# A change to a kernel

A Trainium2 kernel in raw Bass. Each change is traced through the code before it is run; then its result is given, and at the end why.

## The inputs

The reference program's inputs, by name, type and shape:

~~~text
L0_attn_x: float32 [4, 512, 128]
L0_attn_qkv_w: float32 [384, 128]
L0_attn_qkv_b: float32 [384]
L0_attn_proj_w: float32 [128, 128]
L0_attn_proj_b: float32 [128]
L0_ffn_w_gate: int32 [384, 128]
L0_ffn_w_up: int32 [384, 128]
L0_ffn_w_down: int32 [128, 384]
L1_attn_Wq: float32 [128, 128]
L1_attn_bq: float32 [128]
L1_attn_Wk: float32 [128, 128]
L1_attn_bk: float32 [128]
L1_attn_Wv: float32 [128, 128]
L1_attn_bv: float32 [128]
L1_attn_Wo: float32 [128, 128]
L1_attn_bo: float32 [128]
L1_attn_src_blocks: int32 [3]
L1_attn_tgt_blocks: int32 [3]
L1_ffn_gate_w: float32 [8, 128]
L1_ffn_gate_proj_w: float32 [8, 256, 128]
L1_ffn_up_proj_w: float32 [8, 256, 128]
L1_ffn_down_proj_w: float32 [8, 128, 256]
~~~

## The kernel

This version passes the check below. Parts that the changes do not touch are left out, as marked.

~~~python
from contextlib import ExitStack
import concourse.bass as bass
from concourse import mybir
F32 = mybir.dt.float32
BF16 = mybir.dt.bfloat16
I32 = mybir.dt.int32
ALU = mybir.AluOpType
ACT = mybir.ActivationFunctionType
AX_X = mybir.AxisListType.X
P = 128
EPS = 1e-5
MASKED = -1e30
def build(nc, x, qkv_wT, qkv_b, proj_wT, proj_b, wg_T, wu_T, wd_T, Wq_T, bq, Wk_T, bk, Wv_T, bv, Wo_T, bo,
          src_blocks, tgt_blocks, router_T, eg_T, eu_T, ed_T, out):
    B, S, D = x.shape
    H, HD = 16, 8
    NT = S // P
    G = 4
    STEPS = H // G
    HID = wg_T.shape[1]
    HB = HID // P
    E, EH = eg_T.shape[1], eg_T.shape[2]
    EB = EH // P
    T = B * S
    CAP = int(1.25 * T / E)
    NB = S // 64
    SLOT = 64
    ROWS = 96
    M_ROW, MASK_ROW = 48, 64
    QSCALE = HD ** -0.5
    NSRC = src_blocks.shape[0]
    x_mid = nc.dram_tensor("x_mid", (B, S, D), F32, kind="Internal").ap()
    v_bounce = nc.dram_tensor("v_bounce", (S, D), F32, kind="Internal").ap()
    with ExitStack() as ctx:
        def sb(name, shape, dt=F32):
            return ctx.enter_context(nc.sbuf_tensor(name, shape, dt))
        def sem(name):
            return ctx.enter_context(nc.semaphore(name))
# ... lines 39 to 85 left out
        QO = sb("QO", [ROWS, H, S], BF16)
        KO = sb("KO", [ROWS, H, S], BF16)
        Vp = sb("Vp", [P, NT, H, 32])
        PT = sb("PT", [P, 4, 2, S])
# ... lines 90 to 109 left out
        ps = ctx.enter_context(nc.psum_tensor("ps", [P, 8, 512], F32))
        def ps_bf(bank):
            return ps[:, bank, :].bitcast(BF16)
        MX_BANK, PV_BANK, SIDE_BANK = 4, 6, 7
        ROUTER_BANK, FIRST_MX_BANK = 3, 6
        K_BANK = 0
        LOGIT_BANK = 5
# ... lines 117 to 140 left out
        N_LOAD = 16 * len(loads)
        N_FIRST = 16 * len(first_loads)
        def first_setup_sync(sp):
            for dst, src in first_loads:
                sp.dma_start(dst, src).then_inc(first_loaded, 16)
        def setup_sync(sp):
            for dst, src in loads:
                sp.dma_start(dst, src).then_inc(loaded, 16)
        def first_setup_pool(pool):
            pool.memset(zero_b[:], 0.0).then_inc(zeros, 1)
            pool.memset(eps_t[:], EPS).then_inc(zeros, 1)
            pool.memset(neg_half[:], -0.5).then_inc(zeros, 1)
            pool.wait_ge(zeros, N_ZERO)
            for n, t in enumerate((ident, ident_bf)):
                pool.memset(t[:], 0.0).then_inc(consts, 1)
                pool.wait_ge(consts, 2 * n + 1)
                pool.affine_select(out=t[:], in_=t[:], compare_op=ALU.not_equal, fill=1.0, base=0,
                                   pattern=[[-1, P]], channel_multiplier=1).then_inc(consts, 1)
# ... lines 159 to 189 left out
        N_ZERO, N_IDENT, N_CONST, N_CLEARED = 3, 4, 14, 6
        def scale_q(eng, layer):
            eng.tensor_scalar(w_qkv[layer][:, 0:D], w_qkv[layer][:, 0:D], QSCALE, None, ALU.mult)
            return eng.tensor_scalar(b_qkv[layer][:, 0:D], b_qkv[layer][:, 0:D], QSCALE, None, ALU.mult)
        def first_setup_vector(dve):
            dve.wait_ge(first_loaded, N_FIRST)
            scale_q(dve, 0).then_inc(first_ready, 1)
            dve.wait_ge(first_ready, 1)
            dve.memset(KO[64:96], 0.0).then_inc(operands_cleared, 1)
        def setup_scalar(act):
            act.wait_ge(zeros, N_ZERO)
            act.copy(QO[64:96], zero_b[64:96].unsqueeze(2).to_broadcast([32, H, S])).then_inc(operands_cleared, 1)
        def setup_vector(dve):
            n = [0]
            def link(ins):
                n[0] += 1
                ins.then_inc(dve_setup, 1)
                dve.wait_ge(dve_setup, n[0])
# ... lines 208 to 229 left out
        def dequantize(pool):
            pool.wait_ge(loaded, N_LOAD)
            for n_w, (i, f) in enumerate(((wg_i, wg), (wu_i, wu), (wd_i, wd))):
                pool.tensor_copy(f[:], i[:]).then_inc(pool_setup, 1)
                pool.wait_ge(pool_setup, n_w + 1)
                pool.tensor_scalar(f[:], f[:], 1.0 / 127.0, None, ALU.mult)
            scale_q(pool, 1).then_inc(ready, 1)
# ... lines 237 to 290 left out
        EXPS = 2 * NT
        M_DMAS = 3
        V_DMAS = 16 * NT * STEPS
        MAXES = NT * G
        def head(s, g):
            return G * s + g
        def max_bank(s, i):
            return (FIRST_MX_BANK if s < 2 else MX_BANK) + i % 2
        def qkv_bank(n, t):
            return t if n is FIRST else SIDE_BANK
        def operand_bank(n, side, j):
            if j < 2:
                return MX_BANK + side
            return K_BANK if side == 1 and n.beside == 0 else ROUTER_BANK
        def turned_max_bank(s):
            return ROUTER_BANK if s == 0 else SIDE_BANK
        def gate_ups(L):
            return HB if L == 0 else E * EB
        def gate_up_weights(L, n):
            if L == 0:
                return wg[:, n * P:(n + 1) * P], wu[:, n * P:(n + 1) * P]
            e, i = n // EB, n % EB
            return eg[:, e, i * P:(i + 1) * P], eu[:, e, i * P:(i + 1) * P]
        def gu_bank(m):
            return m % 3
        class Unit:
            def __init__(self, L, b, beside=None):
                self.L, self.b, self.u = L, b, B * L + b
                self.beside = L if beside is None else beside
        FIRST = Unit(0, 0)
        def load_x(sp, n):
            if n.L == 1:
                sp.wait_ge(stored, 16 * n.b + 32)
            src = (x if n.L == 0 else x_mid)[n.b]
            sp.dma_start(x_next[:], src.rearrange("(t p) d -> p t d", p=P)).then_inc(x_loaded, 16)
        def max_rows_in(sp, w, s):
            sp.wait_ge(mT_ready, STEPS * w.u + s + 1)
            for i in range(3):
                sp.dma_start(QO[M_ROW + i:M_ROW + i + 1, G * s:G * s + G, :],
                             mT[G * i:G * i + G, s % 2, :]).then_inc(m_rows, 16)
        def place_values_1(sp, n):
            sp.wait_ge(pv_done, NT * STEPS * n.u)
            sp.wait_ge(qkv_read, NT * n.u + NT)
            sp.dma_start(v_bounce.rearrange("(t p) d -> p t d", p=P), v_nat[:]).then_inc(v_stored, 16)
            sp.wait_ge(v_stored, 16 * n.b + 16)
            v_pos = v_bounce.rearrange("(h k t) (c d) -> k (t c) h d", h=H, k=NT, c=H)
            for k in range(NT):
                for s in range(STEPS):
                    heads, c = slice(G * s, G * s + G), s % 2
                    sp.dma_start(Vp[:, k, heads, HD * c:HD * c + HD], v_pos[k][:, heads, :]).then_inc(v_loaded, 16)
        def store_x(sp, w):
            sp.wait_ge(unit_done, w.u + 2)
            dst = (x_mid if w.L == 0 else out)[w.b]
            sp.dma_start(dst.rearrange("(t p) d -> p t d", p=P), x_out[:]).then_inc(stored, 16)
        def sync_unit(sp, w, n):
            if n is not None:
                sp.wait_ge(x_taken, 2 * w.u + 2)
                load_x(sp, n)
            for s in range(1, STEPS):
                max_rows_in(sp, w, s)
            if n is not None and n.L == 1:
                place_values_1(sp, n)
            if n is not None:
                max_rows_in(sp, n, 0)
            store_x(sp, w)
        def reciprocal_deviation(pool, n):
            pool.wait_ge(mv_ready, n.u + 1)
            pool.tensor_tensor(var_eps[:], mv[:, :, 1], eps_t[:], ALU.add).then_inc(rstd_ready, 1)
            pool.wait_ge(rstd_ready, 2 * n.u + 1)
            pool.tensor_tensor(rstd[:], var_eps[:], neg_half[:], ALU.pow).then_inc(rstd_ready, 1)
        def take_x(pool, w):
            pool.wait_ge(unit_done, w.u + 1)
            pool.tensor_tensor(pool_taker[:, 0], eps_t[:], eps_t[:], ALU.add)
            pool.tensor_tensor(x_in[:], x_next[:], b_proj[w.L][:].unsqueeze(1).to_broadcast([P, NT, D]),
                               ALU.add).then_inc(x_taken, 1)
            pool.tensor_copy(xnT[:], xnT_next[:]).then_inc(x_taken, 1)
        def fill_slots(pool, n):
            pool.wait_ge(p3_ready, n.u + 1)
            pool.tensor_tensor(pool_taker[:, 1], eps_t[:], eps_t[:], ALU.add)
            slot_copy(pool, n, 2, 0).then_inc(R_ready, 1)
        def place_values_0(pool, n):
            if n is not FIRST:
                pool.wait_ge(pv_done, NT * STEPS * n.u)
                pool.tensor_tensor(pool_taker[:, 4], eps_t[:], eps_t[:], ALU.add)
            for c in range(2):
                src = v_nat[:].rearrange("p t (a c g d) -> p c (t a) g d", a=2, c=2, g=G)[:, c]
                dst = Vp[:].rearrange("p t (a c g) f -> p c (t a) g f", c=2, g=G)[:, c, :, :, HD * c:HD * c + HD]
                pool.tensor_copy(dst, src).then_inc(v_placed, 1)
        def pool_unit(pool, w, n):
            take_x(pool, w)
            if n is not None:
                reciprocal_deviation(pool, n)
                fill_slots(pool, n)
                if n.L == 0:
                    place_values_0(pool, n)
        def xnT_mms(pe, n):
            pe.wait_ge(xn_ready, n.u + 1)
            for t in range(NT):
                last = pe.transpose(ps[:, SIDE_BANK, t * P:(t + 1) * P], xn[:, t, :], ident[:])
            last.then_inc(xnT_ps, 1)
        def qkv_mm(pe, n, t):
            if t == 0:
                pe.wait_ge(xnT_ready, n.u + 1)
            elif n is not FIRST:
                pe.wait_ge(qkv_read, NT * n.u + t)
            pe.matmul(ps[:, qkv_bank(n, t), 0:3 * D], xnT_next[:, t * P:(t + 1) * P], w_qkv[n.L][:],
                      start=True, stop=True).then_inc(qkv_ps, 1)
        def operand_transposes(pe, n, side, j):
            ps_done, copied, other, R = ((q_ps, q_copied, k_copied, Rq), (k_ps, k_copied, q_copied, Rk))[side]
            bank = operand_bank(n, side, j)
            if (side, j) == (0, 0):
                pe.wait_ge(R1_ready, 5 * n.u + 5)
                pe.wait_ge(R_ready, n.u + 1)
            if j == 1 or (j == 3 and n.beside == 0):
                pe.wait_ge(copied, 8 * n.u + 2 * j)
            elif j >= 2 and (side, j) != (0, 2) and n.beside == 1:
                pe.wait_ge(other, 8 * n.u + (2 * j + 2 if side == 1 else 2 * j))
            Rv = R[:].rearrange("p (t h) s -> p t (h s)", t=NT)
            for i in range(2 * NT):
                t, c = (i % NT, G * j + 2 * (i // NT)) if n.L == 0 else (j, 2 * i)
                last = pe.transpose(ps_bf(bank)[:, i * P:(i + 1) * P], Rv[:, t, c * SLOT:(c + 2) * SLOT], ident_bf[:])
            last.then_inc(ps_done, 1)
        def max_mm(pe, w, s, i):
            qt, g = i // G, i % G
            if s == 0 and i == 0:
                if w.L == 1:
                    pe.wait_ge(rows_in, 16)
                pe.wait_ge(q_copied, 8 * w.u + 4)
                pe.wait_ge(k_copied, 8 * w.u + 4)
            if s == 2 and i == 0:
                pe.wait_ge(q_copied, 8 * w.u + 8)
                pe.wait_ge(k_copied, 8 * w.u + 8)
            if s > 0 or i >= 2:
                pe.wait_ge(max_read, MAXES * (STEPS * w.u + s) + i - 1)
            h = head(s, g)
            pe.matmul(ps[:, max_bank(s, i), :], QO[:, h, qt * P:(qt + 1) * P], KO[:, h, :],
                      start=True, stop=True).then_inc(max_ps, 1)
        def max_transposes(pe, w, s):
            pe.wait_ge(m_split, STEPS * w.u + s + 1)
            if s == 0:
                pe.wait_ge(k_copied, 8 * w.u + 8)
            for t in range(NT):
                last = pe.transpose(ps_bf(turned_max_bank(s))[0:3 * G, t * P:(t + 1) * P],
                                    mp[:, s % 2, t].rearrange("p i g -> p (i g)"), ident_bf[:])
            last.then_inc(mT_ps, 1)
        def score_mm(pe, w, s, k, g):
            i = 2 * k + g // 2
            if g % 2 == 0 and (s > 0 or i >= 2):
                pe.wait_ge(exp_done, EXPS * (STEPS * w.u + s) + i - 1)
            h = head(s, g)
            mm = pe.matmul(ps[:, 2 * (i % 2) + g % 2, :], KO[:, h, k * P:(k + 1) * P], QO[:, h, :],
                           start=True, stop=True)
            if g % 2 == 1:
                mm.then_inc(st_ps, 1)
        def value_mms(pe, w, s, k):
            pe.wait_ge(exp_done, EXPS * (STEPS * w.u + s) + 2 * k + 2)
            if s == 2 and k == 0:
                pe.wait_ge(o_copied, 2 * w.u + 1)
            if s == 0 and k == 0:
                if w.L == 0:
                    pe.wait_ge(v_placed, 2 * w.u + 2)
                else:
                    pe.wait_ge(v_loaded, V_DMAS * (w.b + 1))
            for g in range(G):
                last = pe.matmul(ps[32 * g:32 * g + 32, PV_BANK, :], Vp[:, k, head(s, g), :],
                                 PT[:, (2 * k + g // 2) % 4, g % 2, :],
                                 start=(s % 2 == 0 and k == 0), stop=(s % 2 == 1 and k == NT - 1))
            last.then_inc(pv_done, 1)
        def gate_up(pe, w, i, between=None):
            L, NG = w.L, gate_ups(w.L)
            for m, weight, done in ((2 * i, gate_up_weights(L, i)[0], gate_ps), (2 * i + 1, gate_up_weights(L, i)[1], up_ps)):
                before = m - 3
                if before >= 0:
                    pe.wait_ge((h_ready if before % 2 else silu_done)[L], NG * w.b + before // 2 + 1)
                pe.matmul(ps[:, gu_bank(m), :], weight, xnT[:], start=True, stop=True).then_inc(done[L], 1)
                if between is not None and m % 2 == 0:
                    between()
        def out_transposes(pe, w):
            for t in range(NT):
                for a in range(2):
                    c0 = ((t % 2) * 2 + a) * P
                    last = pe.transpose(ps[:, 4 + t // 2, c0:c0 + P], o_sb[:, a, t * P:(t + 1) * P], ident[:])
            last.then_inc(oT_ps, 1)
        def normalized_transposes(pe, w):
            pe.wait_ge(on_ready, w.u + 1)
            for t in range(NT):
                last = pe.transpose(ps[:, 4, t * P:(t + 1) * P], o_nat[:, t, :], ident[:])
            last.then_inc(onT_ps, 1)
        def out_mms_0(pe, w):
            pe.wait_ge(onT_ready, w.u + 1)
            pe.wait_ge(h_ready[0], HB * w.b + HB)
            for t in range(NT):
                tok = slice(t * P, (t + 1) * P)
                pe.matmul(ps[:, 5, tok], o_T[:, tok], w_proj[0][:], start=True, stop=False)
                for i in range(HB):
                    last = pe.matmul(ps[:, 5, tok], hT[:, 0, i, tok], wd[:, i, :], start=False, stop=(i == HB - 1))
                if t == NT - 1:
                    last.then_inc(y_ps[0], 1)
                yield t
        def out_mms_1(pe, w):
            pe.wait_ge(onT_ready, w.u + 1)
            for t in range(NT):
                tok = slice(t * P, (t + 1) * P)
                last = pe.matmul(ps[:, 5, tok], o_T[:, tok], w_proj[1][:], start=True, stop=True)
            last.then_inc(y_ps[1], 1)
        def router_mms(pe, w):
            pe.wait_ge(x_taken, 2 * w.u + 2)
            pe.wait_ge(max_read, MAXES * (STEPS * w.u + STEPS))
            for t in range(NT):
                last = pe.matmul(ps[:, LOGIT_BANK, t * E:(t + 1) * E], xnT[:, t * P:(t + 1) * P], w_router[:],
                                 start=True, stop=True)
            last.then_inc(logit_ps, 1)
        def rank_mms(pe, w):
            pe.wait_ge(oh_ready, w.b + 1)
            oh2 = oh[:].rearrange("p t k e -> p (t k e)")
            n_oh = NT * 2 * E
            pe.matmul(ps[:, ROUTER_BANK, 64:64 + n_oh], tri[:], oh2, start=True, stop=True)
            pe.matmul(ps[:, ROUTER_BANK, 128:128 + n_oh], ones_bf[:], oh2,
                      start=True, stop=True).then_inc(rank_ps, 1)
        def expert_out(pe, w, e):
            pe.wait_ge(h_ready[1], E * EB * w.b + (e + 1) * EB)
            if e >= 1:
                pe.wait_ge(y_read, E * w.b + e)
            for t in range(NT):
                tok = slice(t * P, (t + 1) * P)
                for i in range(EB):
                    last = pe.matmul(ps[:, 4 + e % 2, tok], hT[:, e % 2, i, tok], ed[:, e, i, :],
                                     start=(i == 0), stop=(i == EB - 1))
            last.then_inc(y_ps[1], 1)
        TURNS = ((0, 1), (1, 0), (2, 0))
        def side_mms(pe, w, n, s, k):
            if (w.L, s, k) == (1, 2, 0):
                router_mms(pe, w)
            if (s, k) in TURNS:
                if n is not None and s == 1:
                    pe.wait_ge(xnT_ready, n.u + 1)
                if n is not None and s == 2:
                    pe.wait_ge(qkv_read, NT * n.u + 3)
                max_transposes(pe, w, s + 1)
            if n is not None:
                if (s, k) == (0, 3):
                    pe.wait_ge(mT_ready, STEPS * w.u + 2)
                    xnT_mms(pe, n)
                tiles = {(1, 1): 0, (1, 2): 1, (1, 3): 2, (2, 1): 3}
                if (s, k) in tiles:
                    if k == 1:
                        pe.wait_ge(mT_ready, STEPS * w.u + s + 2)
                    qkv_mm(pe, n, tiles[s, k])
                if (s, k) in ((3, 2), (3, 3)):
                    if (w.L, k) == (1, 2):
                        pe.wait_ge(lg_ready, w.b + 1)
                    for side in range(2):
                        operand_transposes(pe, n, side, k - 2)
        def first_maxima(pe, n, i):
            if n is not None:
                max_mm(pe, n, i // MAXES, i % MAXES)
                if i == (MAXES + 4 if n.beside == 0 else 2 * MAXES - 4):
                    max_transposes(pe, n, 0)
        def first_scores(pe, n):
            if n is not None:
                pe.wait_ge(mT_ready, STEPS * n.u + 1)
                pe.wait_ge(m_rows, 16 * M_DMAS * (STEPS * n.u + 1))
                for g in range(G):
                    score_mm(pe, n, 0, 0, g)
        ROUTE_LINKS = 34
        def tensor_unit(pe, w, n):
            for s in range(STEPS):
                if s > 0:
                    pe.wait_ge(m_rows, 16 * M_DMAS * (STEPS * w.u + s + 1))
                for k in range(NT):
                    if (s, k) == (0, 0):
                        pe.wait_ge(max_read, MAXES * (STEPS * w.u + 2))
                        pe.wait_ge(unit_done, w.u + 1)
                    for g in range(G):
                        if s + 2 < STEPS:
                            max_mm(pe, w, s + 2, G * k + g)
                        if (s, k) != (0, 0):
                            score_mm(pe, w, s, k, g)
                    side_mms(pe, w, n, s, k)
                    if k > 0:
                        value_mms(pe, w, s, k - 1)
                value_mms(pe, w, s, NT - 1)
            def operands(side, j):
                if n is not None:
                    operand_transposes(pe, n, side, j)
            def maxima(a, z):
                for i in range(a, z):
                    first_maxima(pe, n, i)
            pe.wait_ge(x_taken, 2 * w.u + 2)
            pe.wait_ge(ready, 1)
            gate_up(pe, w, 0)
            if w.L == 1:
                rank_mms(pe, w)
            gate_up(pe, w, 1)
            pe.wait_ge(o_copied, 2 * w.u + 2)
            maxima(0, 2)
            out_transposes(pe, w)
            if w.L == 0:
                maxima(2, 4)
                gate_up(pe, w, 2, lambda: maxima(4, 5))
                operands(0, 2)
                maxima(5, 7)
                pe.wait_ge(h_ready[0], HB * w.b + 2)
                operands(1, 2)
                maxima(7, 9)
                normalized_transposes(pe, w)
                maxima(9, 12)
                operands(0, 3)
                maxima(12, 14)
                operands(1, 3)
                maxima(14, 17)
                for t in out_mms_0(pe, w):
                    maxima(17 + 2 * t, 19 + 2 * t)
                maxima(25, 29)
                first_scores(pe, n)
                maxima(29, 32)
            else:
                maxima(2, 4)
                gate_up(pe, w, 2)
                maxima(4, 6)
                normalized_transposes(pe, w)
                gate_up(pe, w, 3)
                maxima(6, 8)
                out_mms_1(pe, w)
                for e in range(E):
                    if e == E - 1:
                        pe.wait_ge(h_ready[1], E * EB * (w.b + 1))
                        first_scores(pe, n)
                    expert_out(pe, w, e)
                    if e + 2 < E:
                        at = 8 + 4 * e
                        gate_up(pe, w, (e + 2) * EB)
                        maxima(at, at + 2)
                        gate_up(pe, w, (e + 2) * EB + 1)
                        if e == 0:
                            pe.wait_ge(route_chain, ROUTE_LINKS * (w.b + 1))
                        if e < 4:
                            operands(e % 2, 2 + e // 2)
                        maxima(at + 2, at + 4)
        def xnT_copy(act, n):
            act.wait_ge(xnT_ps, n.u + 1)
            act.copy(xnT_next[:], ps[:, SIDE_BANK, :]).then_inc(xnT_ready, 1)
        def operand_copies(copy, wait, n, side, j):
            ps_done, copied, buf = ((q_ps, q_copied, QO), (k_ps, k_copied, KO))[side]
            bank = operand_bank(n, side, j)
            wait(ps_done, 4 * n.u + j + 1)
            for r in range(2):
                src = ps_bf(bank)[SLOT * r:SLOT * r + SLOT, :]
                heads = buf[0:SLOT, G * j:G * j + G]
                if n.L == 0:
                    src, dst = src.rearrange("p (i n) -> p i n", i=2), heads[:, r:G:2, :]
                else:
                    src = src.rearrange("p (i n) -> p i n", n=P)
                    dst = heads.rearrange("p h (t c) -> p c (h t)", c=H)[:, r:H:2, :]
                copy(dst, src).then_inc(copied, 1)
        def maxima_copy(act, w, s):
            act.wait_ge(mT_ps, STEPS * w.u + s + 1)
            act.copy(mT[:, s % 2, :], ps_bf(turned_max_bank(s))[0:3 * G, 0:S]).then_inc(mT_ready, 1)
        def exponential(act, w, s, i):
            act.wait_ge(st_ps, EXPS * (STEPS * w.u + s) + i + 1)
            if s > 0 or i >= 4:
                act.wait_ge(pv_done, NT * (STEPS * w.u + s) + i // 2 - 1)
            act.activation(PT[:, i % 4], ps[:, 2 * (i % 2):2 * (i % 2) + 2, :], ACT.Exp).then_inc(exp_done, 1)
        def output_copy(act, w, a):
            act.wait_ge(pv_done, NT * (STEPS * w.u + 2 * a + 2))
            act.copy(o_sb[:, a, :], ps[:, PV_BANK, :]).then_inc(o_copied, 1)
        def silu(act, w, i):
            L, NG = w.L, gate_ups(w.L)
            act.wait_ge(gate_ps[L], NG * w.b + i + 1)
            if i >= 2:
                act.wait_ge(h_ready[L], NG * w.b + i - 1)
            act.activation(sil[:, i % 2, :], ps[:, gu_bank(2 * i), :], ACT.Silu).then_inc(silu_done[L], 1)
        def onT_copy(act, w):
            act.wait_ge(onT_ps, w.u + 1)
            act.copy(o_T[:], ps[:, 4, :]).then_inc(onT_ready, 1)
        def scalar_unit(act, w, n):
            for s in range(STEPS):
                for i in range(EXPS):
                    exponential(act, w, s, i)
                    if (s, (i - 1) // 2) in TURNS and i % 2 == 1:
                        maxima_copy(act, w, s + 1)
                    if n is not None and (s, i) == (0, 7):
                        xnT_copy(act, n)
                    if (w.L, s, i) == (1, 2, 5):
                        act.wait_ge(lg_ready, w.b + 1)
                        act.activation(r_t[:, 1], r_t[:, 0], ACT.Exp).then_inc(rexp_done, 1)
                if s % 2 == 1:
                    output_copy(act, w, s // 2)
            def operands(side, j):
                if n is not None:
                    operand_copies(act.copy, act.wait_ge, n, side, j)
            silu(act, w, 0)
            silu(act, w, 1)
            silu(act, w, 2)
            if w.L == 0:
                operands(0, 2)
                operands(1, 2)
                onT_copy(act, w)
                operands(0, 3)
                operands(1, 3)
            else:
                onT_copy(act, w)
                silu(act, w, 3)
                for e in range(E - 2):
                    for i in range(EB):
                        silu(act, w, (e + 2) * EB + i)
                    if e < 4:
                        operands(e % 2, 2 + e // 2)
            if n is not None:
                maxima_copy(act, n, 0)
        def statistics(dve, n):
            dve.wait_ge(x_loaded, 16 * n.u + 16)
            for t in range(NT):
                last = dve.bn_stats(stats[:, t, :], x_next[:, t, :])
            last.then_inc(stats_done, 1)
            dve.wait_ge(stats_done, n.u + 1)
            dve.tensor_copy(wait_taker[:], eps_t[:])
            for t in range(NT):
                last = dve.bn_aggr(mv[:, t, :], stats[:, t, :])
            last.then_inc(mv_ready, 1)
        def normalize(dve, n):
            dve.wait_ge(rstd_ready, 2 * n.u + 2)
            for t in range(NT):
                last = dve.tensor_scalar(xn[:, t, :], x_next[:, t, :], mv[:, t, 0:1], rstd[:, t:t + 1],
                                         ALU.subtract, ALU.mult)
            last.then_inc(xn_ready, 1)
        def read_qkv(dve, n, t):
            dve.wait_ge(qkv_ps, NT * n.u + t + 1)
            bias = b_qkv[n.L]
            bank = qkv_bank(n, t)
            dve.tensor_tensor(qk[:, :, t, :], ps[:, bank, 0:2 * D].rearrange("p (i d) -> p i d", i=2),
                              bias[:, 0:2 * D].rearrange("p (i d) -> p i d", i=2), ALU.add)
            dve.tensor_tensor(v_nat[:, t, :], ps[:, bank, 2 * D:3 * D], bias[:, 2 * D:3 * D],
                              ALU.add).then_inc(qkv_read, 1)
        def slot_copy(eng, n, i, side):
            a, z, step = (((0, 3, 1), (2, 5, 1)), ((3, 6, 2), (1, 6, 4)), ((4, 5, 1), (0, 1, 1)))[i][side]
            slots = (Rq, Rk)[side][:, :, 0:48].rearrange("p n (s d) -> p n s d", d=HD)[:, :, a:z:step, :]
            return eng.tensor_copy(slots, part[i][:, side].unsqueeze(2).to_broadcast(
                [P, NT * H, len(range(a, z, step)), HD]))
        def split_qk(dve, n):
            flat = [t[:].rearrange("p q t d -> p (q t d)") for t in (qk, rest[0], rest[1])]
            parts = [t[:].rearrange("p q n d -> p (q n d)") for t in part]
            dve.wait_ge(qkv_read, NT * n.u + NT)
            for i in range(3):
                done = (p1_ready, p2_ready, p3_ready)[i]
                dve.tensor_copy(parts[i], flat[i]).then_inc(done, 1)
                dve.wait_ge(done, n.u + 1)
                if i < 2:
                    left = (r1_ready, r2_ready)[i]
                    dve.tensor_tensor(flat[i + 1], flat[i], parts[i], ALU.subtract).then_inc(left, 1)
                    dve.wait_ge(left, n.u + 1)
            for i, side in ((0, 0), (0, 1), (1, 0), (1, 1), (2, 1)):
                slot_copy(dve, n, i, side).then_inc(R1_ready, 1)
        def read_max(dve, w, s, i):
            dve.wait_ge(max_ps, MAXES * (STEPS * w.u + s) + i + 1)
            dve.tensor_reduce(mx[:, s % 2].rearrange("p t g -> p (t g)")[:, i:i + 1],
                              ps[:, max_bank(s, i), :], AX_X, ALU.max).then_inc(max_read, 1)
        def split_max(dve, w, s):
            m, r, p = mx[:, s % 2], mr[:, s % 2], mp[:, s % 2]
            base = 4 * (STEPS * w.u + s)
            dve.wait_ge(max_read, MAXES * (STEPS * w.u + s + 1))
            if s >= 2:
                dve.wait_ge(mT_ps, STEPS * w.u + s - 1)
            dve.tensor_scalar(p[:, :, 0, :], m, -1.0, None, ALU.mult).then_inc(m_chain, 1)
            dve.wait_ge(m_chain, base + 1)
            dve.scalar_tensor_tensor(out=r, in0=m, scalar=-1.0, in1=p[:, :, 0, :], op0=ALU.mult,
                                     op1=ALU.subtract).then_inc(m_chain, 1)
            dve.wait_ge(m_chain, base + 2)
            dve.tensor_copy(p[:, :, 1, :], r).then_inc(m_chain, 1)
            dve.wait_ge(m_chain, base + 3)
            dve.tensor_tensor(r, r, p[:, :, 1, :], ALU.subtract).then_inc(m_chain, 1)
            dve.wait_ge(m_chain, base + 4)
            dve.tensor_copy(p[:, :, 2, :], r).then_inc(m_split, 1)
        def attention_out(dve, w):
            dve.wait_ge(oT_ps, w.u + 1)
            oT = ps[:, 4:6, :].rearrange("p k (n f) -> p (k n) f", f=P)
            dve.reciprocal(rden[:], oT.rearrange("p n (g f) -> p n g f", g=G)[:, :, :, 16:18]).then_inc(rden_ready, 1)
            dve.wait_ge(rden_ready, w.u + 1)
            for a in range(2):
                for c in range(2):
                    src = oT.rearrange("p (t a) (g f) -> p a t g f", a=2, g=G)[:, a, :, :, HD * c:HD * c + HD]
                    dst = o_nat[:].rearrange("p t (s g d) -> p s t g d", g=G, d=HD)[:, 2 * a + c]
                    den = rden[:].rearrange("p (t a) g c -> p a c t g", a=2)[:, a, c]
                    last = dve.tensor_tensor(dst, src, den.unsqueeze(3).to_broadcast([P, NT, G, HD]), ALU.mult)
            last.then_inc(on_ready, 1)
        def gated(dve, w, i):
            L, NG = w.L, gate_ups(w.L)
            dve.wait_ge(up_ps[L], NG * w.b + i + 1)
            dve.wait_ge(silu_done[L], NG * w.b + i + 1)
            if L == 1 and i >= 2 * EB and i % EB == 0:
                dve.wait_ge(y_ps[1], (E + 1) * w.b + i // EB)
            dst = hT[:, 0, i, :] if L == 0 else hT[:, (i // EB) % 2, i % EB, :]
            dve.tensor_tensor(dst, ps[:, gu_bank(2 * i + 1), :], sil[:, i % 2, :], ALU.mult).then_inc(h_ready[L], 1)
        def chain(dve, sem_, base):
            links = [0]
            def link(ins):
                links[0] += 1
                ins.then_inc(sem_, 1)
                dve.wait_ge(sem_, base + links[0])
            return link, links
        def wide(v):
            return v.unsqueeze(2).to_broadcast([P, NT, E])
        def read_logits(dve, w, link):
            dve.wait_ge(logit_ps, w.b + 1)
            lg = ps[:, LOGIT_BANK, 0:NT * E].rearrange("p (t e) -> p t e", e=E)
            link(dve.tensor_reduce(r_s[:, 0], lg, AX_X, ALU.max))
            dve.tensor_tensor(r_t[:, 0], lg, wide(r_s[:, 0]), ALU.subtract).then_inc(lg_ready, 1)
# ... lines 798 to 802 left out
            for k in range(2):
                link(dve.tensor_reduce(r_s[:, 2 + k], r_p[:], AX_X, ALU.max))
                link(dve.tensor_tensor(r_t[:, 2], r_p[:], wide(r_s[:, 2 + k]), ALU.is_equal))
                link(dve.scalar_tensor_tensor(out=r_t[:, 3], in0=r_t[:, 2], scalar=-99.0, in1=iota_hi[:],
                                              op0=ALU.mult, op1=ALU.add))
                link(dve.tensor_reduce(r_s[:, 4], r_t[:, 3], AX_X, ALU.min))
                link(dve.tensor_tensor(oh[:, :, k, :], iota_e[:], wide(r_s[:, 4]), ALU.is_equal))
                if k == 0:
                    link(dve.scalar_tensor_tensor(out=r_p[:], in0=oh[:, :, 0, :], scalar=-2.0, in1=r_p[:],
                                                  op0=ALU.mult, op1=ALU.add))
            dve.tensor_tensor(r_s[:, 0], r_s[:, 2], r_s[:, 3], ALU.add).then_inc(oh_ready, 1)
            dve.wait_ge(oh_ready, w.b + 1)
            link(dve.tensor_scalar(r_s[:, 1], r_s[:, 0], 1e-9, None, ALU.add))
            link(dve.reciprocal(r_s[:, 0], r_s[:, 1]))
            link(dve.tensor_tensor(r_s[:, 5:7], r_s[:, 2:4], r_s[:, 0:1].to_broadcast([P, 2, NT]), ALU.mult))
        def combine_weights(dve, w, link):
            dve.wait_ge(rank_ps, w.b + 1)
            NK = 2 * E
            link(dve.tensor_copy(tot[:].rearrange("p t k -> p (t k)"), ps[:, ROUTER_BANK, 128:128 + NT * NK]))
            for t in range(NT):
                link(dve.tensor_tensor(rk[:, t, :], ps[:, ROUTER_BANK, 64 + t * NK:64 + (t + 1) * NK],
                                       carry[:, t % 2, :], ALU.add))
                link(dve.tensor_tensor(carry[:, (t + 1) % 2, :], carry[:, t % 2, :], tot[:, t, :], ALU.add))
            rk4 = rk[:].rearrange("p t (k e) -> p t k e", e=E)
            for k in range(2):
                link(dve.tensor_scalar(r_t[:, 2], rk4[:, :, k, :], float(CAP), None, ALU.is_le))
                link(dve.tensor_tensor(r_t[:, 3], r_t[:, 2], oh[:, :, k, :], ALU.mult))
                dst = comb[:] if k == 0 else r_t[:, 0]
                link(dve.tensor_tensor(dst, r_t[:, 3], wide(r_s[:, 5 + k]), ALU.mult))
            link(dve.tensor_tensor(comb[:], comb[:], r_t[:, 0], ALU.add))
        def residual(dve, w, bank):
            dve.wait_ge(stored, 16 * w.u + 16)
            dve.wait_ge(x_taken, 2 * w.u + 2)
            return dve.tensor_tensor(x_out[:], ps[:, bank, :].rearrange("p (t d) -> p t d", d=D), x_in[:], ALU.add)
        def first_maxima_read(dve, n, i):
            if n is not None:
                read_max(dve, n, i // MAXES, i % MAXES)
                if i % MAXES == MAXES - 1:
                    split_max(dve, n, i // MAXES)
        def vector_unit(dve, w, n):
            for s in range(2, STEPS):
                for k in range(NT):
                    for g in range(G):
                        read_max(dve, w, s, G * k + g)
                    if n is not None:
                        if (s, k) == (2, 1):
                            statistics(dve, n)
                        if (s, k) == (2, 2):
                            normalize(dve, n)
                        if s == 3 and k >= 1:
                            read_qkv(dve, n, k - 1)
                split_max(dve, w, s)
            if w.L == 1:
                link, links = chain(dve, route_chain, ROUTE_LINKS * w.b)
                read_logits(dve, w, link)
            if n is not None:
                read_qkv(dve, n, 3)
                split_qk(dve, n)
                if (w.L, n.L) == (0, 1):
                    setup_vector(dve)
            if w.L == 1:
                choose_experts(dve, w, link)
            if n is not None:
                for j in range(2):
                    for side in range(2):
                        operand_copies(dve.tensor_copy, dve.wait_ge, n, side, j)
            def maxima(a, z):
                for i in range(a, z):
                    first_maxima_read(dve, n, i)
            gated(dve, w, 0)
            maxima(0, 2)
            attention_out(dve, w)
            gated(dve, w, 1)
            if w.L == 0:
                maxima(2, 7)
                gated(dve, w, 2)
                maxima(7, 25)
                dve.wait_ge(y_ps[0], w.b + 1)
                residual(dve, w, 5).then_inc(unit_done, 1)
                maxima(25, 32)
            else:
                maxima(2, 4)
                gated(dve, w, 2)
                maxima(4, 8)
                gated(dve, w, 3)
                combine_weights(dve, w, link)
                assert links[0] == ROUTE_LINKS, links[0]
                dve.wait_ge(y_ps[1], (E + 1) * w.b + 1)
                residual(dve, w, 5).then_inc(y_read, 1)
                for e in range(E):
                    at = 8 + 4 * e
                    if e + 2 < E:
                        gated(dve, w, (e + 2) * EB)
                    dve.wait_ge(y_ps[1], (E + 1) * w.b + e + 2)
                    dve.wait_ge(y_read, E * w.b + e + 1)
                    for t in range(NT):
                        last = dve.scalar_tensor_tensor(
                            out=x_out[:, t, :], in0=ps[:, 4 + e % 2, t * P:(t + 1) * P],
                            scalar=comb[:, t, e:e + 1], in1=x_out[:, t, :], op0=ALU.mult, op1=ALU.add)
                    last.then_inc(y_read if e + 1 < E else unit_done, 1)
                    if e + 2 < E:
                        maxima(at, at + 2)
                        gated(dve, w, (e + 2) * EB + 1)
                        maxima(at + 2, at + 4)
        def all_units(eng, unit):
            with eng.Fori(0, B - 1) as b:
                unit(eng, Unit(0, b), Unit(0, b + 1))
            unit(eng, Unit(0, B - 1), Unit(1, 0, beside=0))
            with eng.Fori(0, B - 1) as b:
                unit(eng, Unit(1, b), Unit(1, b + 1))
            unit(eng, Unit(1, B - 1), None)
        block = ctx.enter_context(nc.Block())
        @block.sync
        def _(sp):
            load_x(sp, FIRST)
            first_setup_sync(sp)
            setup_sync(sp)
            sp.sem_inc(unit_done, 1)
            sp.sem_inc(stored, 16)
            sp.wait_ge(consts, N_CONST)
            sp.wait_ge(operands_cleared, 2)
            sp.dma_start(KO[MASK_ROW:MASK_ROW + NB, :, :],
                         onehot_k[:].unsqueeze(1).to_broadcast([NB, H, S])).then_inc(key_rows_in, 16)
            max_rows_in(sp, FIRST, 0)
            with sp.Fori(0, B - 1) as b:
                sync_unit(sp, Unit(0, b), Unit(0, b + 1))
            w, n = Unit(0, B - 1), Unit(1, 0, beside=0)
            sp.wait_ge(x_taken, 2 * w.u + 2)
            load_x(sp, n)
            for s in range(1, STEPS):
                max_rows_in(sp, w, s)
            sp.wait_ge(pv_done, NT * STEPS * n.u)
            sp.wait_ge(mask_ready, 1)
            sp.dma_start(QO[MASK_ROW:MASK_ROW + NB, :, :],
                         mask_q[:].unsqueeze(1).to_broadcast([NB, H, S])).then_inc(rows_in, 16)
            place_values_1(sp, n)
            max_rows_in(sp, n, 0)
            store_x(sp, w)
            with sp.Fori(0, B - 1) as b:
                sync_unit(sp, Unit(1, b), Unit(1, b + 1))
            sync_unit(sp, Unit(1, B - 1), None)
            sp.wait_ge(stored, 16 * 2 * B + 16)
        @block.gpsimd
        def _(pool):
            first_setup_pool(pool)
            reciprocal_deviation(pool, FIRST)
            setup_pool(pool)
            fill_slots(pool, FIRST)
            place_values_0(pool, FIRST)
            dequantize(pool)
            all_units(pool, pool_unit)
        @block.vector
        def _(dve):
            dve.wait_ge(zeros, N_ZERO)
            statistics(dve, FIRST)
            normalize(dve, FIRST)
            first_setup_vector(dve)
            for t in range(NT):
                read_qkv(dve, FIRST, t)
            dve.wait_ge(cleared, N_CLEARED)
            split_qk(dve, FIRST)
            for j in range(2):
                for side in range(2):
                    operand_copies(dve.tensor_copy, dve.wait_ge, FIRST, side, j)
            for i in range(2 * MAXES):
                first_maxima_read(dve, FIRST, i)
            all_units(dve, vector_unit)
        @block.scalar
        def _(act):
            setup_scalar(act)
            xnT_copy(act, FIRST)
            for j in range(2, 4):
                for side in range(2):
                    operand_copies(act.copy, act.wait_ge, FIRST, side, j)
            maxima_copy(act, FIRST, 0)
            all_units(act, scalar_unit)
        @block.tensor
        def _(pe):
            pe.wait_ge(consts, N_IDENT)
            xnT_mms(pe, FIRST)
            pe.wait_ge(first_ready, 1)
            for t in range(NT):
                qkv_mm(pe, FIRST, t)
            pe.wait_ge(consts, N_CONST)
            pe.wait_ge(cleared, N_CLEARED)
            for j in range(2):
                for side in range(2):
                    operand_transposes(pe, FIRST, side, j)
            pe.wait_ge(key_rows_in, 16)
            for i in range(2 * MAXES):
                if i % 6 == 2 and i < 24:
                    operand_transposes(pe, FIRST, i // 6 % 2, 2 + i // 12)
                first_maxima(pe, FIRST, i)
            first_scores(pe, FIRST)
            with pe.Fori(0, B - 1) as b:
                tensor_unit(pe, Unit(0, b), Unit(0, b + 1))
            tensor_unit(pe, Unit(0, B - 1), Unit(1, 0, beside=0))
            with pe.Fori(0, B - 1) as b:
                tensor_unit(pe, Unit(1, b), Unit(1, b + 1))
            tensor_unit(pe, Unit(1, B - 1), None)
def kernel(L0_attn_x, L0_attn_qkv_w, L0_attn_qkv_b, L0_attn_proj_w, L0_attn_proj_b, L0_ffn_w_gate, L0_ffn_w_up,
           L0_ffn_w_down, L1_attn_Wq, L1_attn_bq, L1_attn_Wk, L1_attn_bk, L1_attn_Wv, L1_attn_bv, L1_attn_Wo,
           L1_attn_bo, L1_attn_src_blocks, L1_attn_tgt_blocks, L1_ffn_gate_w, L1_ffn_gate_proj_w,
           L1_ffn_up_proj_w, L1_ffn_down_proj_w):
    import numpy as np
    import concourse.bacc as bacc
    from concourse.bass_utils import run_bass_kernel_spmd
    def T(a, *axes):
        return np.ascontiguousarray(np.transpose(np.asarray(a), axes or None))
    arrays = {
        "x": np.asarray(L0_attn_x),
        "qkv_wT": T(L0_attn_qkv_w), "qkv_b": np.asarray(L0_attn_qkv_b),
        "proj_wT": T(L0_attn_proj_w), "proj_b": np.asarray(L0_attn_proj_b),
        "wg_T": T(L0_ffn_w_gate), "wu_T": T(L0_ffn_w_up), "wd_T": T(L0_ffn_w_down),
        "Wq_T": T(L1_attn_Wq), "bq": np.asarray(L1_attn_bq),
        "Wk_T": T(L1_attn_Wk), "bk": np.asarray(L1_attn_bk),
        "Wv_T": T(L1_attn_Wv), "bv": np.asarray(L1_attn_bv),
        "Wo_T": T(L1_attn_Wo), "bo": np.asarray(L1_attn_bo),
        "src_blocks": np.asarray(L1_attn_src_blocks), "tgt_blocks": np.asarray(L1_attn_tgt_blocks),
        "router_T": T(L1_ffn_gate_w),
        "eg_T": T(L1_ffn_gate_proj_w, 2, 0, 1), "eu_T": T(L1_ffn_up_proj_w, 2, 0, 1),
        "ed_T": T(L1_ffn_down_proj_w, 0, 2, 1),
    }
    nc = bacc.Bacc("TRN2", target_bir_lowering=False, num_devices=1)
    args = {n: nc.dram_tensor("in_" + n, a.shape, mybir.dt.from_np(a.dtype), kind="ExternalInput").ap()
            for n, a in arrays.items()}
    out = nc.dram_tensor("out_y", arrays["x"].shape, F32, kind="ExternalOutput").ap()
    build(nc, out=out, **args)
    r = run_bass_kernel_spmd(nc, [{"in_" + n: a for n, a in arrays.items()}], core_ids=[0])
    return r.results[0]["out_y"]
~~~

## The check

Each version is built for the chip and then run in the instruction-level simulator with its race detector on. The run must end, and the outputs must be finite and agree with the reference within bounds. A version can fail by a data race, a semaphore race, a deadlock, NaN or inf, wrong values, a read of memory that it has not written, or a refusal by the build. The simulator fills memory that was never written with NaN and refuses most reads of bytes that still belong to an earlier tile. The race detector takes semaphore waits and drains, with what follows from them, as order. Queue order serves between TensorE's matmuls and transposes, except in the row-tile case below; on another engine it does not order a compute instruction's write after an earlier compute instruction's read, whatever the distance. It also counts as data races, when nothing orders them, two engines on one PSUM bank and 32-partition quadrant, reads included; two matmuls from different row tiles of one tiling mode into one bank and quadrant; and two Pool instructions in which different Q7 cores both read or both write the same 16 partitions, the cores being counted from each operand's start partition. A wait on an engine's compute instruction covers its earlier compute instructions. Most reads of SBUF or PSUM bytes last written under another tensor's name are refused, padding included.

## Change 1, to the kernel above

~~~diff
--- before.py
+++ after.py
@@ -544,7 +544,7 @@
         def first_maxima(pe, n, i):
             if n is not None:
                 max_mm(pe, n, i // MAXES, i % MAXES)
-                if i == (MAXES + 4 if n.beside == 0 else 2 * MAXES - 4):
+                if i == (MAXES + 3 if n.beside == 0 else 2 * MAXES - 4):
                     max_transposes(pe, n, 0)
         def first_scores(pe, n):
             if n is not None:
@@ -601,9 +601,8 @@
                 maxima(14, 17)
                 for t in out_mms_0(pe, w):
                     maxima(17 + 2 * t, 19 + 2 * t)
-                maxima(25, 29)
+                maxima(25, 32)
                 first_scores(pe, n)
-                maxima(29, 32)
             else:
                 maxima(2, 4)
                 gate_up(pe, w, 2)
@@ -990,8 +989,8 @@
                     operand_transposes(pe, FIRST, side, j)
             pe.wait_ge(key_rows_in, 16)
             for i in range(2 * MAXES):
-                if i % 6 == 2 and i < 24:
-                    operand_transposes(pe, FIRST, i // 6 % 2, 2 + i // 12)
+                if i % 5 == 2 and i < 20:
+                    operand_transposes(pe, FIRST, i // 5 % 2, 2 + i // 10)
                 first_maxima(pe, FIRST, i)
             first_scores(pe, FIRST)
             with pe.Fori(0, B - 1) as b:
~~~

### Trace

1. The diff, hunk by hunk.
 - In `first_maxima`, the trigger for `max_transposes(pe, n, 0)` with `n.beside == 0` moves from i = 20 to i = 19 (MAXES = 16). It touches bank 3, `mp[:, 0]`, `m_split`, `k_copied`, `mT_ps`.
 - In `tensor_unit`, L = 0 branch, `first_scores` moves behind maxima 29..31. It touches banks 0 to 3 and banks 6/7, `max_ps`, `st_ps`.
 - In the first block, `operand_transposes` goes from i = 2, 8, 14, 20 to a period of 5. It touches banks 3 and 0, `q_ps`, `k_ps`.

2. Which operands does the new start-up loop issue? `i % 5 == 2 and i < 20` gives 2, 7, 12, 17. `i // 5 % 2` gives 0, 1, 0, 1 and `2 + i // 10` gives 2, 2, 3, 3. The calls are (0,2), (1,2), (0,3), (1,3). ACT copies for j = 2, 3 and side 0, 1, the same order. All four are issued, none twice.

3. Can the earlier trigger wait for something PE has not issued? At i = 19, FIRST, PE needs `m_split` 1 and `k_copied` 8. The last transposes, (1,3), went out at i = 17. ACT's copies then bring `k_copied` to 8. Had the period stayed 6, (1,3) at i = 20 would come after the wait at 19; the third hunk avoids this. In a unit, `operands(1, 3)` precedes `maxima(14, 17)`, and i = 19 is in `maxima(19, 21)` at t = 1. Closed on both paths.

4. Is `m_split` reachable? `max_mm(1, 3)` waits for `max_read` 64u + 18, so DVE has to read 16 and 17. DVE runs `split_max(0)` after read 15, before these. That split needs only `max_read` 64u + 16 and its own chain; `mT_ps` is waited on only for s >= 2. No cycle.

5. Bank reuse in the start-up loop. (0,3) at i = 12 writes bank 3 and waits for `q_copied` 6, both ACT copies of (0,2). (1,3) at i = 17 writes bank 0 and waits for `k_copied` 6. (0,2) and (1,2) reuse banks 3 and 0 from FIRST's qkv; `R1_ready` 5, waited on at (0,0), follows `qkv_read` 4 in DVE's `split_qk`. ACT can raise the copied counts past 4 only after i = 2, and `max_mm` at i = 0 waited for 4 on both, so DVE and ACT increments do not mix.

6. Bank 3 at i = 19. Its last reader is ACT's copy of (0,3). ACT copies (1,3) later, and a wait on an engine's compute instruction covers its earlier compute instructions, so `k_copied` 8u + 8 covers bank 3. Between i = 19 and the old i = 20, PE issues only max matmuls into banks 6/7. In a unit, `out_mms_0` writes bank 5; its group for t = 1 has ended before the yield, so clearing bits of bank 3 harms no open sum.

7. Does the row DMA now start too soon? The max matmul reads all 96 rows of QO, and `max_rows_in(n, 0)` writes rows 48..50, heads 0..3. It waits for `mT_ready`, behind `mT_ps`, behind `m_split`, behind 16 reads of step 0. All step-0 matmuls are thus complete. Matmuls 16..31 read heads 4..7, ACT's late copies write heads 8..15. No bytes overlap.

8. Does `mT[:, 0]` still hold rows of w when ACT overwrites it? The DMA for step 2 of w is covered by PE's `m_rows` wait before step 2 scores, which ACT follows through `st_ps`. Closed.

9. Can `maxima(25, 32)` hang before `first_scores`? PE has raised `y_ps[0]` at t = 3. DVE reads 7..24, waits for `y_ps[0]`, does the residual, then reads 25..31. PE i = 25 needs 24 reads, i = 26 needs 25; i = 27 needs read 25, after the residual. The residual needs `stored` 16u + 16, the previous unit's store (or the initial `sem_inc`), and `x_taken`, which PE awaited earlier. Nothing there needs a score. PE i = 31 needs 30 reads, supplied. Read 31 and `split_max(1)` do not wait on scores either.

10. Do the later scores meet new conflicts? They write banks 0..3; matmuls 29..31 use 6/7. `mT_ready` covers ACT's read of bank 3, and `k_copied` 8 covers bank 0. `h_ready[0]` at HB, waited on in `out_mms_0`, covers the gate/up banks 0..2. The next unit still waits for `max_read` 32, so value matmuls into bank 6 follow the last read. ACT's exponentials start later; SP's rows 0 do not depend on them.

11. The L = 1 branch keeps trigger 28 and its own score position. Left-out `setup_pool`, `setup_vector` and `choose_experts` hold no edited line. No memory, shape or operand changes.

12. No fault stands. The riskiest new access is the i = 19 transpose into bank 3, closed by `pe.wait_ge(k_copied, 8 * w.u + 8)` together with (1,3) now issued at 17. The forecast is a pass.

Verdict before the run: it passes the check (chance of passing: 95 in 100).

### Result

The version passed the check.

## Why change 1 passed

A near version deadlocked:

~~~text
DeadlockException: Deadlock detected!
simulate(): machine quiescent with 56 timeline(s) still parked — deadlock:
  core 0 I-2440: parked on SemWait { wait: SyncWait { sync_type: semaphore, id: 134, ant_name: Some("k_ps"), wait_mode: sem_ge_imm, wait_value: Some(4), wait_reg: None }, receive_overhead_ns: 8 }
  core 0 I-3450: parked on SemWait { wait: SyncWait { sync_type: semaphore, id: 136, ant_name: Some("k_copied"), wait_mode: sem_ge_imm, wait_value: Some(8), wait_reg: None }, receive_overhead_ns: 29 }
[cut]
~~~

From that version to this one:

~~~diff
--- before.py
+++ after.py
@@ -990,6 +990,6 @@
             pe.wait_ge(key_rows_in, 16)
             for i in range(2 * MAXES):
-                if i % 6 == 2 and i < 24:
-                    operand_transposes(pe, FIRST, i // 6 % 2, 2 + i // 12)
+                if i % 5 == 2 and i < 20:
+                    operand_transposes(pe, FIRST, i // 5 % 2, 2 + i // 10)
                 first_maxima(pe, FIRST, i)
             first_scores(pe, FIRST)
~~~

The edit is most exposed in the start-up loop. `max_transposes(pe, n, 0)` now fires at i = `MAXES + 3` = 19 and, before its transposes, executes `pe.wait_ge(k_copied, 8 * w.u + 8)` behind the `m_split` wait. For FIRST, `k_copied` gets 4 from the DVE copies (j = 0, 1) and 2 from ACT's copy of (1,2). The last 2 come from ACT's copy of (1,3), which waits for `k_ps` 4, raised only by the (1,3) transposes. With `if i % 5 == 2 and i < 20:` these are issued at i = 17, before the wait.

The near version kept period 6, so (1,3) came at i = 20. PE stopped at 19 on a count that needs its own later instruction. The message shows both halves: one instruction parked on `k_ps` at 4, another on `k_copied` at 8. They are likely ACT's copy of (1,3) and PE's transposes, since it names no engine. The rule is from the code: a queue cannot pass a wait whose increment depends on a later instruction of the same queue. The earlier kernel had its trigger at 20, and `operand_transposes` at i = 20 stands before `first_maxima` in the loop body. In `tensor_unit`, `operands(1, 3)` precedes `maxima(14, 17)`, so 19 is safe there too.

The trace in hindsight. Step 3 decided it: it named period 6 with the trigger at 19 as the order that fails, which the near version's message bears out. Recounted: transposes at 2, 7, 12, 17; `max_mm` at i = 19 needs 64u + 18 reads; i = 25 needs 24, i = 26 needs 25, i = 27 needs 26 (read 25 included), i = 31 needs 30. The pass agrees with the closures in steps 4 to 10 on bank 3, bank 0 and the moved `first_scores`; in the simulator only, a chip run being not run. No step rested on left-out lines.

To carry over. When a wait is moved earlier in one engine's queue, list every increment it counts and check that no producer chain depends on a later instruction of that queue, in the start-up loop as well as in the steady units.
